# A change to a kernel

A Trainium2 kernel in raw Bass. Each change is traced through the code before it is run; then its result is given, and at the end why.

## The inputs

The reference program's inputs, by name, type and shape:

~~~text
L0_attn_a_x: float32 [4, 1024, 128]
L0_attn_a_w_in: float32 [128, 128]
L0_attn_a_w_x: float32 [128, 96]
L0_attn_a_w_dt: float32 [64, 128]
L0_attn_a_b_dt: float32 [128]
L0_attn_a_A_log: float32 [128, 16]
L0_attn_a_Dp: float32 [128]
L0_attn_b_w_in: float32 [128, 384]
L0_attn_b_b_in: float32 [384]
L0_attn_b_w_conv: float32 [384, 1, 3]
L0_attn_b_b_conv: float32 [384]
L0_attn_b_w1: float32 [3, 64]
L0_attn_b_b1: float32 [64]
L0_attn_b_w2: float32 [64, 64]
L0_attn_b_b2: float32 [64]
L0_attn_b_w3: float32 [64, 128]
L0_attn_b_filt_bias: float32 [128]
L0_attn_b_w_out: float32 [128, 128]
L0_attn_b_b_out: float32 [128]
L0_ffn_Wr: float32 [128, 8]
L0_ffn_br: float32 [8]
L0_ffn_W1: float32 [8, 128, 128]
L0_ffn_b1: float32 [8, 128]
L0_ffn_W2: float32 [8, 128, 128]
L0_ffn_b2: float32 [8, 128]
~~~

## The kernel

This version passes the check below. Parts that the changes do not touch are left out, as marked.

~~~python
from contextlib import ExitStack
import numpy as np
import concourse.bass as bass
from concourse import mybir
F32 = mybir.dt.float32
BF16 = mybir.dt.bfloat16
I32 = mybir.dt.int32
ALU = mybir.AluOpType
ACT = mybir.ActivationFunctionType
AX = mybir.AxisListType.X
P = 128
BATCH, SEQ, D = 4, 1024, 128
TOKENS = BATCH * SEQ
TILES = TOKENS // P
BT = SEQ // P
HALF = SEQ // 2
HT = HALF // P
STATES = 16
RANK = 64
GROUP = P // STATES
GROUPS = D // GROUP
PARTS = 3
QUARTER = 32
QG = QUARTER // GROUP
EXPERTS = 8
# ... lines 26 to 29 left out
EPS = 1e-5
WIDE = D + 1
ZEROED = 16 * (3 * BATCH + 1)
C_ID, C_FLIP, C_TRI = 0, P, 2 * P
C_SEL = 3 * P
C_RED = C_SEL + QG * P
C_RANK = C_RED + QG * QUARTER
# ... lines 37 to 39 left out
def constant_table():
# ... lines 41 to 45 left out
    for s in range(QG):
        for part in range(PARTS):
            for p in range(P):
                t[part * QUARTER + s * GROUP + p % GROUP, C_SEL + s * P + p] = 1.0
    for s in range(QG):
        t[r, C_RED + s * QUARTER + s * GROUP + r % GROUP] = 1.0
# ... lines 52 to 55 left out
CREDIT = 2 * GROUPS
# ... lines 57 to 85 left out
def need(eng, sem, count):
    eng.wait_ge(sem, count + CREDIT)
def alone(plan, eng, name):
    eng.sem_inc(plan.passed[name], 1)
def bank(ps, i, n=1):
    return ps[:, i * HALF:(i + n) * HALF]
def build(nc, t):
    with ExitStack() as ctx:
        ps = ctx.enter_context(nc.psum_tensor("ps", [P, 8 * HALF], F32))
        plan = Plan(nc, ctx, ctx)
        m = {"x": plan.sb("x", [P, TOKENS]),
# ... lines 97 to 99 left out
             "stats": plan.sb("stats", [P, BT, 6]), "moments": plan.sb("moments", [P, BT, 2]),
             "spread": plan.sb("spread", [P, 3, TILES]), "neg_mean": plan.sb("neg_mean", [P, 3, TILES]),
# ... lines 102 to 106 left out
        with ExitStack() as early:
            plan.memory = early
            m["zeroed"] = plan.dma_sem("zeroed")
            m["skip"], m["skip_in"] = plan.sb("skip", [P, 1]), plan.dma_sem("skip_in")
# ... lines 111 to 116 left out
def project(plan, ps, m, t):
# ... lines 118 to 120 left out
    m["states"] = states = sb("states", [P, GROUPS * SEQ])
    exp_z, sp_all = states[:, GROUPS * SEQ - 2 * TOKENS:GROUPS * SEQ - TOKENS], states[:, GROUPS * SEQ - TOKENS:]
# ... lines 123 to 129 left out
    stats, moments = sb("in_stats", [P, 2, HT, 6]), sb("in_moments", [P, 2, HT, 2])
    spread, rstd = sb("in_spread", [P, 2, HT]), sb("in_rstd", [P, 2, HT])
# ... lines 132 to 135 left out
    a_p = sb("a_p", [P, GROUPS])
    m["scale_p"], m["bias_p"] = scale_p, bias_p = sb("scale_p", [P, GROUPS]), sb("bias_p", [P, GROUPS])
    m["sel"], m["red"] = sb("sel", [P, QG * P], BF16), sb("red", [P, QG * QUARTER])
    part, rest = sb("part", [P, PARTS * SEQ], BF16), sb("rest", [P, SEQ])
    dtu = sb("dtu", [P, SEQ])
    m["stack"] = stack = sb("stack", [PARTS * QUARTER, QUARTER // GROUP, TOKENS], BF16)
# ... lines 142 to 154 left out
    def _(sp):
# ... lines 156 to 160 left out
        sp.dma_start(m["skip"][:, :], t["a_Dp"].rearrange("(d o) -> d o", o=1)).then_inc(m["skip_in"], 16)
# ... lines 162 to 167 left out
        for b in range(BATCH):
# ... lines 169 to 172 left out
            for a in range(PARTS):
                sp.dma_start(stack[a * QUARTER:(a + 1) * QUARTER, :, b * SEQ:(b + 1) * SEQ],
                             m["steps"][:, (b * PARTS + a) * SEQ:(b * PARTS + a + 1) * SEQ].rearrange(
                                 "(q r) s -> r q s", r=QUARTER)).then_inc(stacked[b], 16)
# ... lines 177 to 181 left out
    def _(pool):
# ... lines 183 to 186 left out
        def remainder(b):
# ... lines 188 to 190 left out
            pool.tensor_tensor(rest[:, :], sp_all[:, bass.ds(b * SEQ, SEQ)], part[:, 0:SEQ], ALU.subtract).then_inc(rest_done, 1)
        def deviation(b):
            for q in range(2):
                need(pool, moments_done, b * 2 + (q + 1))
                pool.tensor_tensor(rstd[:, q, :], spread[:, q, :], m["neg_half"][:, 0:HT], ALU.pow).then_inc(rstd_done, 1)
        deviation(0)
        deviation(1)
        with pool.Fori(1, BATCH - 1) as b:
            for q in range(2):
                need(pool, moments_done, b * 2 + (q + 3))
                pool.tensor_tensor(rstd[:, q, :], spread[:, q, :], m["neg_half"][:, 0:HT], ALU.pow).then_inc(rstd_done, 1)
# ... lines 202 to 206 left out
    def _(act):
# ... lines 208 to 216 left out
        act.copy(w_low[:, :], ps[0:RANK, HALF:HALF + D])
        act.copy(w_b[:, :], ps[:, 2 * HALF:2 * HALF + P])
        act.copy(w_c[:, :], ps[:, 3 * HALF:3 * HALF + P]).then_inc(fold_done, 1)
        need(act, fold_psum, 3)
        act.copy(w_z[:, :], ps[:, 4 * HALF:4 * HALF + D]).then_inc(fold_done, 1)
        def logarithm(b):
            need(act, exp_done, b * 2 + 2)
            cols = bass.ds(b * SEQ, SEQ)
            act.activation(exp_z[:, cols], exp_z[:, cols], ACT.Ln, bias=1.0).then_inc(ln_done, 1)
        def first_part(b):
            need(act, sp_done, b + 1)
            need(act, parts_free, b)
            act.copy(part[:, 0:SEQ], sp_all[:, bass.ds(b * SEQ, SEQ)]).then_inc(hi_done, 1)
# ... lines 230 to 232 left out
        def tokens(b):
            for q in range(2):
                need(act, xt_psum, b * 2 + (q + 1))
                need(act, c_psum, b * 2 + q - 1)
                act.copy(xn_t[:, q, :], bank(ps, q)).then_inc(xt_ready, 1)
        def projections(b, q):
            cols = bass.ds(b * SEQ + q * HALF, HALF)
            need(act, z_psum, b * 2 + (q + 1))
            act.activation(abs_z[:, q, :], bank(ps, 2), ACT.Abs, bias=b_dt[:, 0:1]).then_inc(abs_done, 1)
            need(act, u_psum, b * 2 + (q + 1))
            act.copy(u[:, cols], bank(ps, 3)).then_inc(u_taken, 1)
            need(act, b_psum, b * 2 + (q + 1))
            act.copy(inp[:, cols], bank(ps, 4)).then_inc(b_taken, 1)
            need(act, c_psum, b * 2 + (q + 1))
            act.copy(c_rows[:, cols], bank(ps, 5)).then_inc(c_taken, 1)
        def exponentials(b):
            for q in range(2):
                need(act, abs_done, b * 2 + (q + 1))
                act.activation(exp_z[:, bass.ds(b * SEQ + q * HALF, HALF)], abs_z[:, q, :], ACT.Exp,
# ... lines 252 to 271 left out
    def _(dve):
        def statistics_of(b, q):
            for i in range(HT):
                dve.bn_stats(stats[:, q, i, :], x[:, bass.ds(b * SEQ + (q * HT + i) * D, D)])
            dve.drain()
            for i in range(HT):
                dve.bn_aggr(moments[:, q, i, :], stats[:, q, i, :])
            dve.drain()
            dve.tensor_scalar(spread[:, q, :], moments[:, q, :, 1], EPS, None, ALU.add).then_inc(moments_done, 1)
        def normalize(b, q):
            need(dve, rstd_done, b * 2 + (q + 1))
            need(dve, xt_psum, b * 2 + q - 1)
            for i in range(HT):
                last = dve.tensor_scalar(xn[:, q, i * D:(i + 1) * D], x[:, bass.ds(b * SEQ + (q * HT + i) * D, D)],
                                         moments[:, q, i, 0:1], rstd[:, q, i:i + 1], ALU.subtract, ALU.mult)
            last.then_inc(xn_ready, 1)
        def positive(b, q):
            need(dve, abs_done, b * 2 + (q + 1))
            dve.tensor_scalar(sp_all[:, bass.ds(b * SEQ + q * HALF, HALF)], bank(ps, 2), b_dt[:, 0:1], 0.0,
                              ALU.add, ALU.max).then_inc(z_taken, 1)
        def softplus(b):
            cols = bass.ds(b * SEQ, SEQ)
            dve.drain()
            need(dve, ln_done, b + 1)
            dve.tensor_tensor(sp_all[:, cols], sp_all[:, cols], exp_z[:, cols], ALU.add).then_inc(sp_done, 1)
        def step_times_u(b):
            cols = bass.ds(b * SEQ, SEQ)
            dve.drain()
            need(dve, q_psum, b)
            need(dve, u_taken, b * 2 + 2)
            dve.scalar_tensor_tensor(out=dtu[:, :], in0=sp_all[:, cols], scalar=DT_MIN / (DT_MAX - DT_MIN), in1=u[:, cols],
                                     op0=ALU.add, op1=ALU.mult).then_inc(dtu_done, 1)
# ... lines 304 to 306 left out
        def input_rows(b):
            cols = bass.ds(b * SEQ, SEQ)
            need(dve, q_psum, b + 1)
            dve.tensor_tensor(inp[:, cols], inp[:, cols], bank(ps, 6, 2), ALU.mult).then_inc(inp_done, 1)
# ... lines 311 to 317 left out
        dve.tensor_copy(m["sel"][:, :], const[:, C_SEL:C_SEL + QG * P])
        dve.tensor_copy(m["red"][:, :], const[:, C_RED:C_RED + QG * QUARTER])
        dve.wait_ge(x_in[1], 16)
        dve.wait_ge(weights_in, 16 * 4)
        for q in range(2):
            statistics_of(1, q)
            positive(0, q)
            normalize(1, q)
        need(dve, a_exp, 1)
        dve.tensor_scalar(a_neg[:, :], a_neg[:, :], -1.0, None, ALU.mult)
        dve.tensor_scalar(scale_p[:, :], a_p[:, :], -(DT_MAX - DT_MIN), None, ALU.mult)
        dve.tensor_scalar(bias_p[:, :], a_p[:, :], -DT_MIN, None, ALU.mult)
        dve.drain()
        rep = a_neg[:, :].rearrange("p (n o) -> p n o", o=1).broadcast_to([P, STATES, GROUP])
        dve.tensor_scalar(a_range[:, :].rearrange("p (n j) -> p n j", j=GROUP), rep, DT_MAX - DT_MIN, None,
                          ALU.mult).then_inc(a_made, 1)
        dve.wait_ge(x_in[2], 16)
        dve.wait_ge(x_in[3], 16)
        with dve.Fori(1, BATCH - 1) as b:
            statistics_of(b + 1, 0)
            softplus(b - 1)
            positive(b, 0)
            step_times_u(b - 1)
            normalize(b + 1, 0)
            statistics_of(b + 1, 1)
            positive(b, 1)
            normalize(b + 1, 1)
            third_part(b - 1)
            input_rows(b - 1)
        softplus(BATCH - 2)
        step_times_u(BATCH - 2)
        positive(BATCH - 1, 0)
        positive(BATCH - 1, 1)
        third_part(BATCH - 2)
        input_rows(BATCH - 2)
        softplus(BATCH - 1)
        step_times_u(BATCH - 1)
        third_part(BATCH - 1)
        input_rows(BATCH - 1)
    @plan.on("tensor")
    def _(pe):
        pe.wait_ge(ident_in, 16)
        pe.wait_ge(weights_in, 16 * 4)
        pe.transpose(ps[:, 0:D], w_in[:, :], ident).then_inc(fold_psum, 1)
        need(pe, fold_done, 1)
        rep = lambda a: a.rearrange("p (n o) -> p n o", o=1).broadcast_to([P, STATES, GROUP])
        pe.matmul(ps[0:RANK, HALF:HALF + D], w_x[:, 0:RANK], w_in_t[:, :], start=True, stop=True)
        pe.matmul(ps[:, 2 * HALF:2 * HALF + P], w_in_t[:, :], rep(w_x[:, RANK:RANK + STATES]), start=True, stop=True)
        pe.matmul(ps[:, 3 * HALF:3 * HALF + P], w_in_t[:, :], rep(w_x[:, RANK + STATES:]), start=True,
                  stop=True).then_inc(fold_psum, 1)
        need(pe, fold_done, 2)
        pe.matmul(ps[:, 4 * HALF:4 * HALF + D], w_low[:, :], w_dt[:, :], start=True, stop=True).then_inc(fold_psum, 1)
        need(pe, fold_done, 3)
        def transpose(b, q):
            need(pe, xn_ready, b * 2 + (q + 1))
            need(pe, xt_ready, b * 2 + q - 1)
            for i in range(HT):
                last = pe.transpose(ps[:, q * HALF + i * P:q * HALF + (i + 1) * P], xn[:, q, i * D:(i + 1) * D], ident)
            last.then_inc(xt_psum, 1)
        def products(b, q):
            need(pe, xt_ready, b * 2 + (q + 1))
            for w, at, full, taken in ((w_z, 2, z_psum, z_taken), (w_in, 3, u_psum, u_taken),
                                       (w_b, 4, b_psum, b_taken), (w_c, 5, c_psum, c_taken)):
                need(pe, taken, b * 2 + q)
                pe.matmul(bank(ps, at), w[:, :], xn_t[:, q, :], start=True, stop=True).then_inc(full, 1)
        def step_products(b):
            need(pe, dtu_done, b + 1)
            need(pe, inp_done, b)
            for q in range(2):
                last = pe.matmul(bank(ps, 6 + q), a_range[:, :], dtu[:, q * HALF:(q + 1) * HALF], start=True, stop=True)
            last.then_inc(q_psum, 1)
        for q in range(2):
            transpose(0, q)
        for q in range(2):
            products(0, q)
        with pe.Fori(1, BATCH) as b:
            for q in range(2):
                transpose(b, q)
            products(b, 0)
            step_products(b - 1)
            products(b, 1)
        step_products(BATCH - 1)
ON_DVE = (2, 5, 8, 11, 14)
SLOTS = [u % 3 for u in range(GROUPS - 1)] + [1]
# ... lines 402 to 407 stand in the diff
        j -= 1
    return j
def upto(u, on_dve):
    mine = [v for v in range(GROUPS) if (v in ON_DVE) == on_dve]
    return (u // GROUPS) * len(mine) + sum(1 for v in mine if v <= u % GROUPS)
def scan(plan, ps, m, t):
    x, const, u_all = m["x"], m["const"], m["u"]
    inp, c_rows, sel, red, stack = m["inp"], m["c_rows"], m["sel"], m["red"], m["stack"]
    ident = const[:, C_ID:C_ID + P]
    h = m["states"]
    y_t = m["scratch"][:, 0:SEQ]
    skip, skip_in = m["skip"], m["skip_in"]
    warm = plan.sb("warm", [P, 1])
    dt_psum, summed, y_psum = plan.sems("tensor", "dt_psum summed y_psum")
    decay_ready = plan.sem("scalar", "decay_ready")
    scanned, prod_dve, y_taken, x_added = plan.sems("vector", "scanned prod_dve y_taken x_added")
    prod_pool = plan.sem("gpsimd", "prod_pool")
    n_dve, n_pool = len(ON_DVE), GROUPS - len(ON_DVE)
    group = lambda u: QG * (u % QUARTERS) + u // QUARTERS
    slot = lambda u: bank(ps, 2 * SLOTS[u], 2)
    def need_products(eng, b, u):
        need(eng, prod_dve, b * n_dve + upto(u, True))
        need(eng, prod_pool, b * n_pool + upto(u, False))
    @plan.on("tensor")
    def _(pe):
        def broadcast(b, u):
            need(pe, scanned, b * GROUPS + before(u, lambda v: SLOTS[v] == SLOTS[u]) + 1)
            g = group(u)
            for q in range(2):
# ... lines 437 to 466 stand in the diff
                row(0, False)
# ... lines 468 to 476 stand in the diff
        with act.Fori(0, BATCH) as b:
            for u in range(GROUPS):
                need(act, dt_psum, b * GROUPS + (u + 1))
                act.activation(slot(u), slot(u), ACT.Exp, scale=m["scale_p"][:, group(u):group(u) + 1],
                               bias=m["bias_p"][:, group(u):group(u) + 1]).then_inc(decay_ready, 1)
    def multiply(eng, done, b, u):
        need(eng, scanned, b * GROUPS + (u + 1))
        if eng is plan.nc.gpsimd:
            alone(plan, eng, "gpsimd")
        eng.tensor_tensor(h[:, u * SEQ:(u + 1) * SEQ], h[:, u * SEQ:(u + 1) * SEQ], c_rows[:, bass.ds(b * SEQ, SEQ)],
                          ALU.mult).then_inc(done, 1)
# ... lines 488 to 520 stand in the diff
            for u in range(GROUPS):
                if u not in ON_DVE:
                    multiply(pool, prod_pool, b, u)
def late_memory(plan, m, t):
    sb = plan.sb
    for name, shape, dt in (
            ("w_r", [P, EXPERTS], F32), ("b_r", [P, EXPERTS], F32), ("b1", [P, EXPERTS], F32), ("b2", [P, EXPERTS * D], F32),
            ("rx", [P, 2, SEQ], F32), ("rx_t", [P, 2, SEQ], F32), ("gated", [P, 2, BT, WIDE], F32), ("back", [P, BATCH, SEQ], F32),
            ("logit", [P, BT, EXPERTS], F32), ("top", [P, BT], F32), ("below", [P, 2, BT, EXPERTS], F32),
            ("prob", [P, 2, BT, EXPERTS], F32), ("ranked", [P, BT, EXPERTS], F32), ("first", [P, 2, BT], F32),
            ("onehot", [P, 2, BT, EXPERTS], BF16), ("own", [P, EXPERTS], F32), ("prior", [P, 2, EXPERTS], BF16),
            ("total", [P, BT], F32), ("gate", [P, 2, BT], F32), ("cum", [P, BT, EXPERTS], F32), ("pos", [P, BT], F32),
            ("kept", [P, BT], F32), ("inside", [P, BT], F32), ("row", [P, BT], F32), ("offset", [P, BT], F32),
            ("weight", [P, TILES], F32), ("put", [P, 2, BT], I32),
            ("e_w1", [P, 4, D], F32), ("e_w2", [P, 4, D], F32), ("home", [P, EXPERTS, HT], I32), ("unfilled", [P, 2, HT], F32), ("rows", [P, 4, HT, WIDE], F32), ("rows_t", [P, 2, HALF], F32),
            ("hidden", [P, 2, HALF], F32), ("reply", [P, EXPERTS, HALF], F32)):
        m[name] = sb(name, shape, dt)
    m["router_in"] = plan.dma_sem("router_in")
    @plan.on("sync")
    def _(sp):
        for dst, src in ((m["w_r"], t["f_Wr"]), (m["b_r"], t["f_br"].rearrange("(o e) -> o e", o=1).broadcast_to([P, EXPERTS])),
# ... lines 542 to 557 stand in the diff
                       ALU.pow).then_inc(chained, 1)
    need(pool, chained, count)
    return pool.tensor_tensor(m["shift"][:, use, tiles], m["neg_mean"][:, use, tiles], m["rstd"][:, use, tiles], ALU.mult)
class Router:
    TRANSPOSED, LOGITS, COUNTS = 0, 6, 7
    def __init__(self, plan, ps, m, tr):
        self.plan, self.ps, self.m, self.tr = plan, ps, m, tr
        self.moments = plan.sem("vector", "r_moments")
        self.rstd = plan.sem("gpsimd", "r_rstd")
        self.exp, self.gated = plan.sems("scalar", "r_exp r_gated")
        self.logit_psum, self.count_psum = plan.sems("tensor", "r_logit_psum r_count_psum")
        self.normal, self.logit_read, self.below, self.hot, self.gate, self.placed = plan.sems(
            "vector", "r_normal r_logit_read r_below r_hot r_gate r_placed")
        self.put_done = [plan.dma_sem(f"put{b}") for b in range(BATCH)]
    def scattered(self, n):
        return self.put_done[n % BATCH], (n // BATCH + 1) * 16 * BT
    def normalize(self, dve, n):
        m, use = self.m, 0 if n < BATCH else 2
        need(dve, self.rstd, 1 if n < BATCH else n - BATCH + 2)
        need(dve, self.tr.full, self.tr.at("r", n - 2))
        need(dve, self.gated, (n - 1) * BT)
        for i in range(BT):
            tile = n % BATCH * BT + i
            dve.tensor_scalar(m["rx"][:, n % 2, i * D:(i + 1) * D], m["x"][:, tile * D:(tile + 1) * D],
                              m["rstd"][:, use, tile:tile + 1], m["shift"][:, use, tile:tile + 1],
                              ALU.mult, ALU.add).then_inc(self.normal, 1)
    def transpose(self, pe, n):
        self.tr.transpose(pe, "r", n, self.m["rx"][:, n % 2, :], self.normal, n * BT + 1)
    def copy(self, act, n):
        need(act, self.logit_psum, n - 1)
        self.tr.copy(act, "r", n, self.m["rx_t"][:, n % 2, :])
    def logits(self, pe, n):
        self.tr.need_copy(pe, "r", n)
        need(pe, self.logit_read, n)
        for i in range(BT):
            last = pe.matmul(self.ps[:, self.LOGITS * HALF + i * EXPERTS:self.LOGITS * HALF + (i + 1) * EXPERTS],
                             self.m["rx_t"][:, n % 2, i * P:(i + 1) * P], self.m["w_r"][:, :], start=True, stop=True)
        last.then_inc(self.logit_psum, 1)
    def choose(self, dve, n):
        m, q = self.m, n % 2
        wide = lambda a: a.rearrange("p (i o) -> p i o", o=1).broadcast_to([P, BT, EXPERTS])
        same = lambda a: a.rearrange("p (o e) -> p o e", o=1).broadcast_to([P, BT, EXPERTS])
        rank = same(m["const"][:, C_RANK:C_RANK + EXPERTS])
        need(dve, self.logit_psum, n + 1)
        dve.tensor_tensor(m["logit"][:, :, :], bank(self.ps, self.LOGITS)[:, 0:BT * EXPERTS].rearrange("p (i e) -> p i e", e=EXPERTS),
                          same(m["b_r"][:, :]), ALU.add).then_inc(self.logit_read, 1)
        dve.drain()
        dve.tensor_reduce(m["top"][:, :], m["logit"][:, :, :], AX, ALU.max)
        dve.drain()
        need(dve, self.exp, n - 1)
        dve.tensor_tensor(m["below"][:, q, :, :], m["logit"][:, :, :], wide(m["top"][:, :]), ALU.subtract).then_inc(self.below, 1)
        dve.drain()
        dve.scalar_tensor_tensor(out=m["ranked"][:, :, :], in0=m["below"][:, q, :, :], scalar=0.0, in1=rank,
                                 op0=ALU.is_equal, op1=ALU.mult)
        dve.drain()
        dve.tensor_reduce(m["first"][:, q, :], m["ranked"][:, :, :], AX, ALU.max)
        dve.drain()
        need(dve, self.count_psum, n - 1)
        dve.tensor_tensor(m["onehot"][:, q, :, :], wide(m["first"][:, q, :]), rank, ALU.is_equal).then_inc(self.hot, 1)
        if n % BATCH < BATCH - 1:
            dve.drain()
            dve.tensor_reduce(m["own"][:, :], m["onehot"][:, q, :, :].rearrange("p i e -> p e i"), AX, ALU.add)
            dve.drain()
            need(dve, self.count_psum, n)
            dve.tensor_tensor(m["prior"][:, 1 - q, :], m["prior"][:, q, :], m["own"][:, :], ALU.add)
    def probabilities(self, act, n):
        need(act, self.below, n + 1)
        need(act, self.placed, n - 1)
        act.activation(self.m["prob"][:, n % 2, :, :], self.m["below"][:, n % 2, :, :], ACT.Exp).then_inc(self.exp, 1)
    def count(self, pe, n):
        m, q, at = self.m, n % 2, self.COUNTS * HALF
        need(pe, self.hot, n + 1)
        need(pe, self.placed, n)
        counts = self.ps[:, at:at + BT * EXPERTS]
        pe.matmul(counts, m["tri"][:, :], m["onehot"][:, q, :, :].rearrange("p i e -> p (i e)"), start=True, stop=False)
        for i in range(BT - 1):
            pe.matmul(self.ps[:, at + (i + 1) * EXPERTS:at + BT * EXPERTS], m["ones"][:, :],
                      m["onehot"][:, q, i:i + 1, :].broadcast_to([P, BT - 1 - i, EXPERTS]), start=False, stop=False)
        pe.matmul(counts, m["ones"][:, :], m["prior"][:, q:q + 1, :].broadcast_to([P, BT, EXPERTS]),
                  start=False, stop=True).then_inc(self.count_psum, 1)
    def place(self, dve, n):
# ... lines 639 to 641 left out
        dve.tensor_reduce(m["total"][:, :], m["prob"][:, q, :, :], AX, ALU.add)
        dve.drain()
# ... lines 644 to 646 left out
        dve.tensor_tensor(m["cum"][:, :, :], bank(self.ps, self.COUNTS)[:, 0:BT * EXPERTS].rearrange("p (i e) -> p i e", e=EXPERTS),
                          m["onehot"][:, q, :, :], ALU.mult)
        dve.drain()
        dve.tensor_reduce(m["pos"][:, :], m["cum"][:, :, :], AX, ALU.add)
        dve.drain()
        dve.tensor_scalar(m["kept"][:, :], m["pos"][:, :], float(CAP), None, ALU.is_lt)
        dve.scalar_tensor_tensor(out=m["inside"][:, :], in0=m["pos"][:, :], scalar=float(CAP), in1=m["pos"][:, :],
                                 op0=ALU.is_lt, op1=ALU.mult)
        dve.drain()
        dve.scalar_tensor_tensor(out=m["row"][:, :], in0=m["first"][:, q, :], scalar=-float(CAP), in1=m["inside"][:, :],
                                 op0=ALU.mult, op1=ALU.add)
        dve.tensor_tensor(m["weight"][:, b * BT:(b + 1) * BT], m["kept"][:, :], m["gate"][:, q, :], ALU.mult)
        dve.drain()
        dve.scalar_tensor_tensor(out=m["offset"][:, :], in0=m["row"][:, :], scalar=float(EXPERTS * CAP), in1=token,
                                 op0=ALU.add, op1=ALU.subtract)
        dve.drain()
        dve.tensor_tensor(m["offset"][:, :], m["offset"][:, :], m["kept"][:, :], ALU.mult)
        dve.drain()
# ... lines 665 to 667 left out
        dve.tensor_tensor(m["put"][:, q, :], m["offset"][:, :], token, ALU.add).then_inc(self.placed, 1)
# ... lines 669 to 676 left out
    def scatter(self, pool, n):
        m, q = self.m, n % 2
        need(pool, self.placed, n + 1)
        for i in range(BT):
            need(pool, self.gated, n * BT + i + 1)
            pool.indirect_dma_start(out=m["slots"][n // BATCH], out_offset=bass.IndirectOffsetOnAxis(m["put"][:, q, i:i + 1], 0),
                                    in_=m["gated"][:, q, i, :], in_offset=None).then_inc(self.put_done[n % BATCH], 16)
class Transposer:
    def __init__(self, plan, ps, m, order):
        self.ps, self.m, self.order = ps, m, order
# ... lines 687 to 689 left out
    def transpose(self, pe, who, n, src, ready, first):
        at = self.at(who, n)
        for i in range(BT):
            if i % HT == 0:
                need(pe, self.left, at - 3 + i // HT)
            need(pe, ready, first + (i if who != "v" else 0))
            last = pe.transpose(self.ps[:, i * P:(i + 1) * P], src[:, i * D:(i + 1) * D], self.m["const"][:, C_ID:C_ID + P])
            if i % HT == HT - 1:
                last.then_inc(self.full, 1)
    def copy(self, act, who, n, dst):
        at = self.at(who, n)
        for h in range(2):
            need(act, self.full, at - 1 + h)
            act.copy(dst[:, h * HALF:(h + 1) * HALF], bank(self.ps, h)).then_inc(self.left, 1)
    def need_copy(self, pe, who, n, h=1):
        need(pe, self.left, self.at(who, n) - 1 + h)
class Experts:
    ROWS, HIDDEN, REPLY = 0, 2, 4
    PAIRS = EXPERTS // 2
    def __init__(self, plan, ps, m, t, router):
        self.plan, self.ps, self.m, self.t, self.router = plan, ps, m, t, router
# ... lines 711 to 716 left out
        self.all_sent = 16 * EXPERTS * HT
# ... lines 718 to 738 left out
    def tensor(self, pe, layer):
        m, ps, ident = self.m, self.ps, self.m["const"][:, C_ID:C_ID + P]
        with pe.Fori(0, self.PAIRS // 2) as c:
            for k in range(2):
                e = c * 4 + (layer * EXPERTS + 2 * k)
                pe.wait_ge(self.rows_in[k], c * 16 + (layer * (self.PAIRS // 2) + 1) * 16)
                for q in range(2):
                    need(pe, self.rows_t, e + (q - 1))
                    for j in range(HT):
                        last = pe.transpose(ps[:, (self.ROWS + q) * HALF + j * P:(self.ROWS + q) * HALF + (j + 1) * P],
                                            m["rows"][:, 2 * k + q, j, 0:D], ident)
                    last.then_inc(self.rows_psum, 1)
                pe.wait_ge(self.w_in[k], c * 32 + (layer * (self.PAIRS // 2) + 1) * 32)
                for q in range(2):
                    need(pe, self.rows_t, e + (q + 1))
                    need(pe, self.hidden, e + (q - 1))
                    pe.matmul(bank(ps, self.HIDDEN + q), m["e_w1"][:, 2 * k + q, :], m["rows_t"][:, q, :], start=True,
                              stop=True).then_inc(self.hidden_psum, 1)
                for q in range(2):
                    need(pe, self.hidden, e + (q + 1))
                    need(pe, self.reply, e + (q - 1))
                    for j in range(HT):
                        last = pe.matmul(ps[:, (self.REPLY + q) * HALF + j * D:(self.REPLY + q) * HALF + (j + 1) * D],
                                         m["hidden"][:, q, j * P:(j + 1) * P], m["e_w2"][:, 2 * k + q, :], start=True, stop=True)
                    last.then_inc(self.reply_psum, 1)
    def scalar(self, act, layer):
        m, ps = self.m, self.ps
        with act.Fori(0, self.PAIRS) as c:
            e = c * 2 + layer * EXPERTS
            for q in range(2):
                need(act, self.rows_psum, e + (q + 1))
                need(act, self.hidden_psum, e + (q - 1))
                act.copy(m["rows_t"][:, q, :], bank(ps, self.ROWS + q)).then_inc(self.rows_t, 1)
            for q in range(2):
                need(act, self.hidden_psum, e + (q + 1))
                need(act, self.reply_psum, e + (q - 1))
                act.activation(m["hidden"][:, q, :], bank(ps, self.HIDDEN + q), ACT.Relu,
                               bias=m["b1"][:, bass.ds(c * 2 + q, 1)]).then_inc(self.hidden, 1)
    def vector(self, dve, layer):
        m, ps = self.m, self.ps
        if layer:
            dve.wait_ge(self.sent, self.all_sent)
        with dve.Fori(0, self.PAIRS // 2) as c:
            for k in range(2):
                dve.drain()
                dve.wait_ge(self.rows_in[k], c * 16 + (layer * (self.PAIRS // 2) + 1) * 16)
                carried = m["rows"][:, 2 * k:2 * k + 2, :, D]
                own = m["const"][:, bass.ds(c * (4 * HT) + (C_SLOT + 2 * k * HT), 2 * HT)].rearrange("p (e j) -> p e j", j=HT)
                dve.scalar_tensor_tensor(out=m["unfilled"][:, :, :], in0=carried, scalar=0.0, in1=own, op0=ALU.is_equal, op1=ALU.mult)
                dve.drain()
                dve.tensor_tensor(m["home"][:, bass.ds(c * 4 + 2 * k, 2), :], carried, m["unfilled"][:, :, :], ALU.add).then_inc(self.home, 1)
                for q in range(2):
                    e = c * 4 + (2 * k + q)
                    need(dve, self.reply_psum, c * 4 + (layer * EXPERTS + 2 * k + q + 1))
                    dve.tensor_tensor(m["reply"][:, bass.ds(e, 1), :].rearrange("p o (j d) -> p (o j) d", d=D),
                                      bank(ps, self.REPLY + q).rearrange("p (j d) -> p j d", d=D),
                                      m["b2"][:, bass.ds(e * D, D)].rearrange("p (o d) -> p o d", o=1).broadcast_to([P, HT, D]),
                                      ALU.add).then_inc(self.reply, 1)
    def gpsimd(self, pool, layer):
        m = self.m
        for e in range(EXPERTS):
            need(pool, self.reply, layer * EXPERTS + e + 1)
            for j in range(HT):
                pool.indirect_dma_start(out=m["answers"], out_offset=bass.IndirectOffsetOnAxis(m["home"][:, e, j:j + 1], 0),
                                        in_=m["reply"][:, e, j * D:(j + 1) * D], in_offset=None).then_inc(self.sent, 16)
class Answers:
# ... lines 805 to 814 left out
    def add(self, dve, layer, b):
        m = self.m
        dve.wait_ge(self.got[b], (layer + 1) * 16)
        for i in range(BT):
            tile = b * BT + i
            last = dve.scalar_tensor_tensor(out=m["x"][:, tile * D:(tile + 1) * D], in0=m["back"][:, b, i * D:(i + 1) * D],
                                            scalar=m["weight"][:, tile:tile + 1], in1=m["x"][:, tile * D:(tile + 1) * D],
                                            op0=ALU.mult, op1=ALU.add)
        last.then_inc(self.added, 1)
class Conv:
    U0, Y, U2, OUT = 2, 2, 4, 4
    PAD = TAPS - 1
    def __init__(self, plan, ps, m, t, tr):
        self.plan, self.ps, self.m, self.t, self.tr = plan, ps, m, t, tr
# ... lines 829 to 841 left out
        self.mlp_psum, self.flip_psum, self.u_psum, self.y_psum, self.o_psum = plan.sems(
# ... lines 843 to 845 left out
        self.mlp, self.moments, self.s_done, self.y_read, self.z_done, self.x_done = plan.sems(
# ... lines 847 to 859 left out
    def filter_sync(self, sp):
# ... lines 861 to 864 left out
        shifted = bass.AP(tensor=taps.tensor, offset=taps.offset, ap=[[1, P], [1, 2 * P]])
# ... lines 866 to 869 left out
    def filter_tensor(self, pe):
        at = lambda i: slice((2 + i) * HALF, (2 + i) * HALF + 1)
# ... lines 872 to 877 left out
        pe.matmul(self.ps[0:1, 4 * HALF:4 * HALF + D], self.col[:, 1, 3:4], self.w3[:, :], start=True, stop=True).then_inc(self.mlp_psum, 1)
    def toeplitz_tensor(self, pe):
        pe.wait_ge(self.taps_in, 16)
        pe.matmul(self.ps[:, 5 * HALF:5 * HALF + 2 * P], self.m["const"][:, C_FLIP:C_FLIP + P], self.flipped[:, :], start=True,
# ... lines 882 to 890 left out
    def toeplitz_scalar(self, act):
        need(act, self.flip_psum, 1)
        act.copy(self.toep[:, :], self.ps[:, 5 * HALF:5 * HALF + 2 * P]).then_inc(self.toep_done, 1)
    def filter_vector(self, dve):
        dve.wait_ge(self.weights_in, self.n_weights)
        for layer, bias in ((0, self.b1), (1, self.b2)):
            c = lambda i: self.col[:, layer, i:i + 1]
            need(dve, self.mlp_psum, layer + 1)
            dve.tensor_tensor(c(0), self.ps[0:FW, (2 + layer) * HALF:(2 + layer) * HALF + 1], bias[:, :], ALU.add).then_inc(self.mlp, 1)
            need(dve, self.mlp_exp, layer + 1)
            dve.tensor_scalar(c(1), c(1), 1.0, None, ALU.add)
            dve.drain()
            dve.reciprocal(c(2), c(1))
            dve.drain()
            dve.tensor_tensor(c(3), c(0), c(2), ALU.mult).then_inc(self.mlp, 1)
        need(dve, self.mlp_exp, 3)
        need(dve, self.mlp_psum, 3)
        dve.tensor_tensor(self.row[:, 2, :], self.ps[0:1, 4 * HALF:4 * HALF + D], self.row[:, 1, :], ALU.mult).then_inc(self.mlp, 1)
# ... lines 909 to 920 left out
    def streams(self, pe, b):
        for s, at in enumerate((self.U0, self.U2)):
# ... lines 923 to 926 left out
            for q in range(2):
                self.tr.need_copy(pe, "c", b, q)
                last = pe.matmul(bank(self.ps, at + q), self.w_in[:, s, :], self.xt[:, b % 2, q * HALF:(q + 1) * HALF],
                                 start=True, stop=True)
            last.then_inc(self.u_psum, 1)
    def take_streams(self, act, b):
        q = b % 2
        for s, at in enumerate((self.U0, self.U2)):
            need(act, self.u_psum, 2 * b + s + 1)
            need(act, self.s_done, 2 * b - 2 + s)
            act.activation(self.u[:, q, s, self.PAD:], bank(self.ps, at, 2), ACT.Identity,
# ... lines 938 to 945 left out
    def taps(self, dve, b):
        q = b % 2
        for j in range(1, TAPS):
            for s in range(2):
                if j == 1:
                    need(dve, self.s_first, 2 * b + s + 1)
                last = dve.scalar_tensor_tensor(out=self.s[:, q, s, :], in0=self.u[:, q, s, j:j + SEQ],
                                                scalar=self.w_tap[:, s, j:j + 1], in1=self.s[:, q, s, :],
                                                op0=ALU.mult, op1=ALU.add)
                if j == TAPS - 1:
                    last.then_inc(self.s_done, 1)
            if j < TAPS - 1:
                dve.drain()
    def product(self, pool, b):
# ... lines 960 to 962 left out
        pool.tensor_tensor(self.v[:, q, :], self.s[:, q, 1, :], self.s[:, q, 0, :], ALU.mult).then_inc(self.v_done, 1)
    def bias(self, pool, b):
# ... lines 965 to 968 left out
        pool.tensor_tensor(x, x, self.b_out[:, :].rearrange("p (o d) -> p o d", o=1).broadcast_to([P, BT, D]),
                           ALU.add).then_inc(self.biased, 1)
    def v_transpose(self, pe, b):
        self.tr.transpose(pe, "v", b, self.v[:, b % 2, :], self.v_done, b + 1)
    def v_copy(self, act, b):
        need(act, self.y_psum, b - 1)
        self.tr.copy(act, "v", b, self.vt[:, b % 2, :])
    def long_conv(self, pe, b):
# ... lines 977 to 979 left out
        for h in range(2):
            self.tr.need_copy(pe, "v", b, h)
            first = h * HT
            steps = [(first, 2), (first + 2, 2), (first + 1, 2), (first + HT - 1, 1)] + ([(first - 1, 0)] if h else [])
            for j, tiles in steps:
                y0, t0, n = (j, 0, tiles) if tiles else (j + 1, 1, 1)
                last = pe.matmul(self.ps[:, self.Y * HALF + y0 * P:self.Y * HALF + (y0 + n) * P],
                                 self.vt[:, b % 2, j * D:(j + 1) * D], self.toep[:, t0 * P:(t0 + n) * P],
                                 start=j == first, stop=(j, tiles) == steps[-1])
        last.then_inc(self.y_psum, 1)
    def gate_y(self, dve, b):
        q = b % 2
        need(dve, self.y_psum, b + 1)
        need(dve, self.o_psum, b - 1)
        need(dve, self.v_done, b + 1)
        dve.scalar_tensor_tensor(out=self.z[:, q, :], in0=self.v[:, q, :], scalar=self.filt_bias[:, 0:1],
                                 in1=bank(self.ps, self.Y, 2), op0=ALU.mult, op1=ALU.add).then_inc(self.y_read, 1)
        dve.drain()
        dve.tensor_tensor(self.z[:, q, :], self.z[:, q, :], self.s[:, q, 0, :], ALU.mult).then_inc(self.z_done, 1)
    def output(self, pe, b):
# ... lines 1000 to 1002 left out
        for i in range(BT):
            last = pe.matmul(self.ps[:, self.OUT * HALF + i * D:self.OUT * HALF + (i + 1) * D], self.z[:, b % 2, i * P:(i + 1) * P],
                             self.w_out[:, :], start=True, stop=True)
        last.then_inc(self.o_psum, 1)
    def add(self, dve, b):
# ... lines 1008 to 1010 left out
        dve.tensor_tensor(x, x, bank(self.ps, self.OUT, 2), ALU.add).then_inc(self.x_done, 1)
        dve.drain()
# ... lines 1013 to 1017 left out
def mixtures_and_conv(plan, ps, m, t):
# ... lines 1019 to 1068 left out
    def _(dve):
# ... lines 1070 to 1076 left out
        def fetched(b):
            answers.add(dve, 0, b)
            dve.drain()
            statistics(dve, m, 1, b).then_inc(conv.moments, 1)
        def convolved(b):
            conv.add(dve, b)
            statistics(dve, m, 2, b).then_inc(router.moments, 1)
# ... lines 1084 to 1089 left out
        for b in range(BATCH):
            answers.add(dve, 1, b)
    @plan.on("gpsimd")
    def _(pool):
# ... lines 1094 to 1097 left out
        def conv_rstd(b):
            need(pool, conv.moments, b + 1)
            deviations(pool, m, 1, b, 1, c_pow, b + 1).then_inc(conv.rstd, 1)
        def router_rstd(b):
            need(pool, router.moments, b + 1)
# ... lines 1103 to 1109 left out
def kernel(**inputs):
# ... lines 1111 to 1116 left out
    a["a_A_log_p"] = a["a_A_log"].reshape(GROUPS, GROUP, STATES).transpose(2, 1, 0).reshape(P, GROUPS)
# ... lines 1118 to 1129 left out
~~~

## The check

Each version is built for the chip and then run in the instruction-level simulator with its race detector on. The run must end, and the outputs must be finite and agree with the reference within bounds. A version can fail by a data race, a semaphore race, a deadlock, NaN or inf, wrong values, a read of memory that it has not written, or a refusal by the build. The simulator fills memory that was never written with NaN and refuses most reads of bytes that still belong to an earlier tile.

## Change 1, to the kernel above

~~~diff
--- before.py
+++ after.py
@@ -402,6 +402,7 @@
 QUARTERS = D // QUARTER
 LAG = 7
 LAST_SUM = (GROUPS - 1 + LAG) % GROUPS
+AHEAD = 2
 def before(u, same):
     j = u - 1
     while not same(j % GROUPS):
@@ -437,30 +438,29 @@
                 last = pe.matmul(bank(ps, 2 * SLOTS[u] + q), sel[0:PARTS * QUARTER, (g % QG) * P:(g % QG + 1) * P],
                                  stack[:, g // QG, bass.ds(b * SEQ + q * HALF, HALF)], start=True, stop=True)
             last.then_inc(dt_psum, 1)
-        def state_sum(b, r):
+        def state_sum(b, r, q):
             need_products(pe, b, QUARTERS * r + QUARTERS - 1)
             if r == 0:
-                need(pe, x_added, b)
-            for q in range(2):
-                for c in range(QUARTERS):
-                    last = pe.matmul(ps[c * QUARTER:(c + 1) * QUARTER, (6 + q) * HALF:(7 + q) * HALF],
-                                     red[:, r * QUARTER:(r + 1) * QUARTER],
-                                     h[:, (QUARTERS * r + c) * SEQ + q * HALF:(QUARTERS * r + c) * SEQ + (q + 1) * HALF],
-                                     start=r == 0, stop=r == QG - 1)
+                need(pe, x_added, 2 * b + (q - 1))
+            for c in range(QUARTERS):
+                last = pe.matmul(ps[c * QUARTER:(c + 1) * QUARTER, (6 + q) * HALF:(7 + q) * HALF],
+                                 red[:, r * QUARTER:(r + 1) * QUARTER],
+                                 h[:, (QUARTERS * r + c) * SEQ + q * HALF:(QUARTERS * r + c) * SEQ + (q + 1) * HALF],
+                                 start=r == 0, stop=r == QG - 1)
             last.then_inc(summed, 1)
-        def back_to_tokens(b):
-            need(pe, y_taken, b + 1)
-            for i in range(BT):
+        def back_to_tokens(b, q):
+            need(pe, y_taken, 2 * b + (q + 1))
+            for i in range(q * HT, (q + 1) * HT):
                 last = pe.transpose(ps[:, 6 * HALF + i * P:6 * HALF + (i + 1) * P], y_t[:, i * P:(i + 1) * P], ident)
             last.then_inc(y_psum, 1)
         def row(b, behind):
             for u in range(GROUPS):
                 broadcast(b, u)
                 r, late = divmod(u - LAG - QUARTERS + 1, QUARTERS)
-                if u == LAST_SUM + 3 and behind:
-                    back_to_tokens(b - 1)
-                if late == 0 and (r >= 0 or behind):
-                    state_sum(b if r >= 0 else b - 1, r % QG)
+                if u - LAST_SUM - 2 in (0, 1) and behind:
+                    back_to_tokens(b - 1, u - LAST_SUM - 2)
+                if late in (0, 1) and (r >= 0 or behind):
+                    state_sum(b if r >= 0 else b - 1, r % QG, late)
         for b in range(BATCH):
             pe.wait_ge(m["stacked"][b], 16 * PARTS)
             if b == 0:
@@ -468,9 +468,11 @@
         with pe.Fori(1, BATCH) as b:
             row(b, True)
         for r in range(QG):
-            if QUARTERS * r + QUARTERS - 1 + LAG >= GROUPS:
-                state_sum(BATCH - 1, r)
-        back_to_tokens(BATCH - 1)
+            for q in range(2):
+                if QUARTERS * r + QUARTERS - 1 + LAG + q >= GROUPS:
+                    state_sum(BATCH - 1, r, q)
+        for q in range(2):
+            back_to_tokens(BATCH - 1, q)
     @plan.on("scalar")
     def _(act):
         act.activation(warm[:, :], m["bias_p"][:, 0:1], ACT.Exp)
@@ -488,33 +490,39 @@
     @plan.on("vector")
     def _(dve):
         dve.wait_ge(skip_in, 16)
-        def take_sums(b):
-            need(dve, summed, b * QG + QG)
-            dve.scalar_tensor_tensor(out=y_t[:, :], in0=u_all[:, bass.ds(b * SEQ, SEQ)], scalar=skip[:, 0:1],
-                                     in1=bank(ps, 6, 2), op0=ALU.mult, op1=ALU.add).then_inc(y_taken, 1)
-        def add_to_x(b):
-            need(dve, y_psum, b + 1)
-            cols = bass.ds(b * SEQ, SEQ)
-            dve.tensor_tensor(x[:, cols], x[:, cols], bank(ps, 6, 2), ALU.add).then_inc(x_added, 1)
-            dve.drain()
-            statistics(dve, m, 0, b)
+        def take_sums(b, q):
+            need(dve, summed, 2 * QG * b + (2 * QG - 1 + q))
+            dve.scalar_tensor_tensor(out=y_t[:, q * HALF:(q + 1) * HALF], in0=u_all[:, bass.ds(b * SEQ + q * HALF, HALF)],
+                                     scalar=skip[:, 0:1], in1=bank(ps, 6 + q), op0=ALU.mult, op1=ALU.add).then_inc(y_taken, 1)
+        def add_to_x(b, q):
+            need(dve, y_psum, 2 * b + (q + 1))
+            cols = bass.ds(b * SEQ + q * HALF, HALF)
+            dve.tensor_tensor(x[:, cols], x[:, cols], bank(ps, 6 + q), ALU.add).then_inc(x_added, 1)
         def row(b, behind):
             for u in range(GROUPS):
                 need(dve, decay_ready, b * GROUPS + (u + 1))
-                need(dve, summed, b * QG + (u - GROUPS) // QUARTERS + 1)
+                need(dve, summed, 2 * (b * QG + ((u - GROUPS) // QUARTERS + 1)))
                 dve.tensor_tensor_scan(h[:, u * SEQ:(u + 1) * SEQ], slot(u), inp[:, bass.ds(b * SEQ, SEQ)], 0.0,
                                        ALU.mult, ALU.add).then_inc(scanned, 1)
                 if u - 1 in ON_DVE:
                     multiply(dve, prod_dve, b, u - 1)
-                if behind and u == LAST_SUM - 1:
-                    take_sums(b - 1)
-                if behind and u == LAST_SUM + 2:
-                    add_to_x(b - 1)
+                step = u + AHEAD - LAST_SUM
+                if behind and step in (0, 1):
+                    take_sums(b - 1, step)
+                if behind and step in (2, 3):
+                    add_to_x(b - 1, step - 2)
+                if behind and step in (4, 5):
+                    dve.drain()
+                    statistics(dve, m, 0, b - 1, (step - 4) * HT, HT)
         row(0, False)
         with dve.Fori(1, BATCH) as b:
             row(b, True)
-        take_sums(BATCH - 1)
-        add_to_x(BATCH - 1)
+        for q in range(2):
+            take_sums(BATCH - 1, q)
+        for q in range(2):
+            add_to_x(BATCH - 1, q)
+            dve.drain()
+            statistics(dve, m, 0, BATCH - 1, q * HT, HT)
     @plan.on("gpsimd")
     def _(pool):
         with pool.Fori(0, BATCH) as b:
@@ -542,16 +550,16 @@
                          (m["b1"], t["f_b1_t"]),
                          (m["b2"], t["f_b2"].rearrange("(o e) d -> o (e d)", o=1).broadcast_to([P, EXPERTS * D]))):
             sp.dma_start(dst[:, :], src).then_inc(m["router_in"], 16)
-def statistics(dve, m, use, b):
-    tiles = bass.ds(b * BT, BT) if not isinstance(b, int) else slice(b * BT, (b + 1) * BT)
-    for i in range(BT):
-        dve.bn_stats(m["stats"][:, i, :], m["x"][:, bass.ds(b * SEQ + i * D, D)])
+def statistics(dve, m, use, b, first=0, tiles=BT):
+    to = bass.ds(b * BT + first, tiles)
+    for i in range(tiles):
+        dve.bn_stats(m["stats"][:, first + i, :], m["x"][:, bass.ds(b * SEQ + (first + i) * D, D)])
     dve.drain()
-    for i in range(BT):
-        dve.bn_aggr(m["moments"][:, i, :], m["stats"][:, i, :])
+    for i in range(tiles):
+        dve.bn_aggr(m["moments"][:, first + i, :], m["stats"][:, first + i, :])
     dve.drain()
-    dve.tensor_scalar(m["spread"][:, use, tiles], m["moments"][:, :, 1], EPS, None, ALU.add)
-    return dve.tensor_scalar(m["neg_mean"][:, use, tiles], m["moments"][:, :, 0], -1.0, None, ALU.mult)
+    dve.tensor_scalar(m["spread"][:, use, to], m["moments"][:, first:first + tiles, 1], EPS, None, ALU.add)
+    return dve.tensor_scalar(m["neg_mean"][:, use, to], m["moments"][:, first:first + tiles, 0], -1.0, None, ALU.mult)
 def deviations(pool, m, use, first, rows, chained, count):
     tiles = slice(first * BT, (first + rows) * BT)
     pool.tensor_tensor(m["rstd"][:, use, tiles], m["spread"][:, use, tiles], m["neg_half"][:, 0:rows * BT],
~~~

### Trace

1. Hunks, in order.
 - `AHEAD = 2` is added.
 - `state_sum` takes `q`: one half, PSUM bank 6+q. `summed` rises 8 times per batch instead of 4, and the wait on `x_added` becomes `2 * b + (q - 1)`.
 - `back_to_tokens` takes `q`: bank 6+q, half of `y_t`, with `y_taken` and `y_psum` counted twice per batch.
 - PE `row` runs `back_to_tokens` at two values of `u`, and `state_sum` where `late` is 0 or 1.
 - The PE epilogue is split by `q`.
 - DVE `take_sums` and `add_to_x` are split. The scan's wait on `summed` is doubled. The per-batch tail is spread over six values of `u`, and the drain moves from `add_to_x` to its callers.
 - `statistics` gains `first` and `tiles`, which select parts of `stats`, `moments`, `spread` and `neg_mean`.

2. Constants: GROUPS=16, QG=4, QUARTERS=4, LAG=7, HT=4, HALF=512, and LAST_SUM=(15+7)%16=6. PE uses `divmod(u - 10, 4)`.
 - `late` is 0 at u=10 (r=0), 14 (r=1), 2 (r=-2, so 2) and 6 (r=-1, so 3).
 - `late` is 1 at u=11, 15, 3 and 7, with the same r values.
 - `back_to_tokens` runs at u=8 and 9.
 - DVE has step=u-4: `take_sums` at u=4,5, `add_to_x` at 6,7, statistics at 8,9.

3. Does every sum run exactly once? Row 0 has `behind` False, so it emits r=0 at 10,11 and r=1 at 14,15. Row 1 emits batch 0's r=2 at 2,3 and r=3 at 6,7, then its own r=0 and r=1. Row 3 leaves r=2 and r=3 of batch 3. The epilogue condition `QUARTERS * r + QUARTERS - 1 + LAG + q >= GROUPS` gives 10+q and 14+q (at most 15, refused) for r=0,1, and 18 and 22 for r=2,3, so both halves are taken. Eight increments per batch, in the order r then q.

4. `take_sums(b, q)` waits for `2 * QG * b + (2 * QG - 1 + q)`. For b=0 that is 7 for q=0 and 8 for q=1. Increment 7 is (r=3,q=0) and increment 8 is (r=3,q=1). Each half therefore waits for exactly its own finished bank. For b=3 the values are 31 and 32, and 32 is the final total.

5. Does the scan still respect `h`? `need(dve, summed, 2 * (b * QG + ((u - GROUPS) // QUARTERS + 1)))`: at b=1, u=0 gives 2*(4-3)=2, both halves of r=0 of batch 0. u=4 gives 4, u=8 gives 6, u=12 gives 8. Each overwritten quarter has had both halves read. At b=0, u=0 the count is -6, and `CREDIT` of 32 keeps the target at 26. The same credit already covers the negative counts of `before`.

6. Could the earlier `take_sums` deadlock? In row b, DVE at u=4 has issued scan 4, then waits for the sum PE emits at u=6. PE first needs broadcasts 5 and 6, whose slots were last used by 2 and 3: scanned. The products through 15 of batch b-1 also exist, since DVE multiplied 14 at its u=15 and pool's 15 needs only scan 15.
 - DVE u=5 waits for PE u=7; broadcast 7 needs scan 4, done.
 - DVE u=6 (`add_to_x(b-1,0)`) waits for PE u=8; broadcast 8 needs scan 5, done, and `y_taken` from DVE u=4.
 - DVE u=7 waits for PE u=9; broadcast 9 needs scan 6, done, and `y_taken` from DVE u=5.
 - PE u=10 needs `x_added` from DVE u=6 and broadcast 10 needs scan 7; PE u=11 needs DVE u=7 and scan 8.
 No wait points at work behind itself. The spacing is tight: one `u` earlier, DVE u=3 would stand before PE's broadcast 6, which needs scan 3. With `AHEAD` at 2 each needed scan precedes the blocking wait in DVE's order.

7. Bank 6+q, whole life.
 - Sums r=0..3 write it; `take_sums` reads it after `summed`.
 - `need(pe, y_taken, 2 * b + (q + 1))` then admits the transposes. `i` from q*4 to q*4+3 puts the columns at `6 * HALF + i * P`, which lie exactly in bank 6+q.
 - `add_to_x` reads after `y_psum` reaches 2b+q+1.
 - The next batch's r=0 waits for `x_added` at 2b+q-1, which is the count after `add_to_x(b-1, q)`: b=1,q=0 gives 1, q=1 gives 2.
 While DVE reads bank 6, PE may write bank 7. The Trainium skill's PSUM page makes a collision a matter of the same bank and quadrant, so these do not meet.

8. Accumulation: could splitting by half let one `start` clear another group's bits? The clear covers one 2 KiB bank times the quadrants written, per the skill's PSUM page. Each (q, c) group owns bank 6+q and quadrant c, and `start=r == 0` is its first matmul. No transpose enters that bank between r=0 at u=10 and r=3 in the next row. Groups stay separate.

9. `y_t` reuse: `take_sums(b, q)` overwrites a half that `back_to_tokens(b-1, q)` read. DVE has already passed `need(dve, y_psum, ...)` in `add_to_x(b-1, q)`, earlier in its own queue. The read is over.

10. The drain removed from `add_to_x`: does `bn_stats` see old `x`? In the loop, `add_to_x` stands at u=6,7 and `dve.drain()` precedes each `statistics` at 8,9. In the tail, the drain stands between `add_to_x(BATCH - 1, q)` and its statistics. The halves match: tiles q*4..q*4+3 are columns q*512..q*512+511.

11. `statistics` itself: `moments[:, first:first + tiles, 1]` is [128,4] against `bass.ds(b * BT + first, 4)`, equal shapes. Its inner drains remain, and the two halves use disjoint rows of `stats` and `moments`. Later callers get first=0 and tiles=8, as before. `bass.ds` with a plain int already occurs, in `softplus(BATCH - 2)`. The last DVE instruction of the scan is still a statistics write. The consumer's wait for it is in left-out lines, but nothing in it names a counter that changed.

12. Operands: `scalar_tensor_tensor` and `tensor_tensor` each have one PSUM input, and the output is SBUF fp32. `2 * b` puts the integer on the left of a loop value, where printed loop code writes `b * 2`. An expression times an integer already occurs, as `(b - 1) * n_dve` through `need_products`. The printed lines do not show the left-hand form on a loop value; this is a small residual doubt.

13. Weighing: the riskiest new access is the first-round sum of the next batch into bank 6+q, closed by `need(pe, x_added, 2 * b + (q - 1))`. The riskiest wait is DVE's early `take_sums`, closed by broadcasts 6 and 7 needing only scans 3 and 4. Counts, halves and drains all agree, so the forecast is that the version passes.

Verdict before the run: it passes the check (chance of passing: 90 in 100).

### Result

The version passed the check.

## Why change 1 passed

A near version failed with a data race:

~~~text
RaceCondition: Single-core race (core 0)
READ(x) without proper synchronization with prior op WRITE(x) which is DVE instruction #168, but this READ is only synchronized with DVE instructions through #166.
Prior Instruction I-1010 : DVE TensorTensor out=[dt.float32@x_set:R[DVE_tmp_1011][[4096, 128], [1, 512]]] in=[dt.float32@x_set:R[DVE_tmp_1011][[4096, 128], [1, 512]], dt.float32@ps_set+3072:[[4096, 128], [1, 512]]] op=AluOpType.add  update:S[x_added]++1
Current Instruction I-1035 : DVE BNStats out=[dt.float32@stats_set:[[48, 128], [1, 6]]] in=[dt.float32@x_set:R[DVE_tmp_1011][[4096, 128], [1, 128]]] 
~~~

From that version to this one:

~~~diff
--- before.py
+++ after.py
@@ -513,4 +513,5 @@
                     add_to_x(b - 1, step - 2)
                 if behind and step in (4, 5):
+                    dve.drain()
                     statistics(dve, m, 0, b - 1, (step - 4) * HT, HT)
         row(0, False)
~~~

The easiest place to break is the new distance between writing `x` and reading it back. Before the change, `add_to_x` ended with `dve.drain()` directly ahead of `statistics(dve, m, 0, b)`. Now the adds run at u=6 and 7 and the statistics at u=8 and 9. In the loop the `dve.drain()` under `step in (4, 5)` orders them; the final batch has its own drain.

The near version lacks only that loop line. Its message names the pair: I-1010, the add into 512 columns of `x` (DVE #168), and I-1035, a `BNStats` reading 128 columns at the same register offset. These are likely the first half's add and its first tile. Scans and another add stand between, yet the read is synchronized only through #166. That is likely scan 6: the second add waits on `y_psum`, and PE raised it after broadcast 9, which waits for scan 6. Such a chain through PE covers nothing later than the scan.

The deciding rule comes from the message and a skill page: program order on VectorE does not make a read after write safe. The Trainium skill's VectorE page measures stale reads between consecutive ops on that engine (one intervening op removed them there) and says the pipeline flush between ops is no visibility fence; its PSUM page says an explicit drain waits until the engine is idle. What the near version returns on a chip was not run.

The trace in hindsight. The forecast was right. Step 10 decided it: it asked about the removed drain and found one before `statistics` in the loop and in the tail. Step 6 is false in one remark: "The spacing is tight", with the suggestion that one `u` earlier DVE would block because broadcast 6 "needs scan 3"; it does need it, but that does not block. Scan 3 is issued at u=3 ahead of `take_sums` in the same trip; the later steps would need scans 4, 5 and 6, also issued. Two trips earlier, at u=2, it would block. The build settles step 12's doubt about `2 * b`. Step 11's consumer of the last statistics rested on left-out lines. Step 13 ranked the `x_added` wait above the drain the near version lacked.

To carry over. When a same-engine read is moved away from the write that feeds it, find the drain or wait that travels with the read in every copy of the sequence, loop and tail; intervening instructions and waits on other engines may cover only earlier work.
